# A change to a kernel

A Trainium2 kernel in raw Bass. Each change is traced through the code before it is run; then its result is given, and at the end why.

## The inputs

The reference program's inputs, by name, type and shape:

~~~text
x: float32 [64, 32, 256]
ctx_512: float32 [64, 257, 64]
L0_xattn_Wq: float32 [256, 256]
L0_xattn_Wkv_expand: float32 [512, 64]
L0_xattn_Wout: float32 [256, 256]
L0_attn_g_norm: float32 [256]
L0_attn_Wq: float32 [256, 2048]
L0_attn_Wkv: float32 [256, 256]
L0_attn_Wout: float32 [2048, 256]
L0_attn_g_out: float32 [256]
L0_ffn_Wr: float32 [16, 256]
L0_ffn_br: float32 [16]
L0_ffn_W1: float32 [1024, 256]
L0_ffn_W2: float32 [256, 1024]
L1_xattn_Wq: float32 [2048, 256]
L1_xattn_w_kc_q: float32 [16, 128, 192]
L1_xattn_w_kc_kv: float32 [16, 128, 64]
L1_xattn_W_qr: float32 [16, 192, 64]
L1_xattn_W_kr: float32 [16, 64, 64]
L1_xattn_Wo: float32 [256, 2048]
L1_attn_Wq: float32 [16, 256, 16]
L1_attn_bq: float32 [16, 16]
L1_attn_Wk: float32 [4, 256, 16]
L1_attn_bk: float32 [4, 16]
L1_attn_Wv: float32 [4, 256, 16]
L1_attn_bv: float32 [4, 16]
L1_ffn_router_w: float32 [256, 8]
L1_ffn_gate_w: float32 [8, 256, 512]
L1_ffn_up_w: float32 [8, 256, 512]
L1_ffn_down_w: float32 [8, 512, 256]
~~~

## The kernel

This version passes the check below. Parts that the changes do not touch are left out, as marked.

~~~python
import concourse.bass as bass
from concourse import mybir
from contextlib import ExitStack
F32 = mybir.dt.float32
BF16 = mybir.dt.bfloat16
I32 = mybir.dt.int32
U32 = mybir.dt.uint32
ALU = mybir.AluOpType
ACT = mybir.ActivationFunctionType
X_AXIS = mybir.AxisListType.X
P = 128
BATCH, SEQ, DIM = 64, 32, 256
KEYS, CTX = 257, 64
TOKENS = BATCH * SEQ
TILES = TOKENS // P
TB = P // SEQ
KC = DIM // P
# ... lines 18 to 20 left out
PER = HEADS // GROUPS
# ... lines 22 to 47 left out
        self.engine, self.semaphore, self.per = engine, semaphore, per
# ... lines 49 to 57 left out
def run_steps(engine, step, first, last, full_from, full_to, unroll=2, tiles=TILES):
    def alone(i):
        step(i, i % 2, lambda d: 0 <= i + d < tiles)
    for i in range(first, full_from):
        alone(i)
    count = (full_to - full_from + 1) // unroll * unroll
    with engine.Fori(full_from, full_from + count - unroll + 1, unroll) as r:
        for k in range(unroll):
            step(r + k if k else r, (full_from + k) % 2, lambda d: True)
    for i in range(full_from + count, last + 1):
        alone(i)
def row(tensor, t):
    return tensor[:, bass.ds(t, 1), :].rearrange("p a n -> p (a n)")
class Moments:
# ... lines 72 to 84 left out
    def roots(self, engine, semaphore, eps, scale=1.0, tiles=range(TILES), x=None, fresh=None):
# ... lines 86 to 115 left out
    def apply(self, t, x, out):
        return self.nc.vector.tensor_scalar(out, x, row(self.moments, t)[:, 0:1], self.factors[:, bass.ds(t, 1)],
# ... lines 118 to 163 left out
def wait_count(engine, semaphore, count):
    if not isinstance(count, int) or count > 0:
        engine.wait_ge(semaphore, count)
def small_attention(nc, name, scope, moments, x_sb, consts, ident, ident16, causal16, made, loaded, cross, w,
# ... lines 168 to 177 left out
    q_blocks = sb("q_blocks", [P, KC, PER, P])
# ... lines 179 to 181 left out
    v_stage = [nc.dram_tensor(f"{name}_v_stage{u}", (P, own, block_w), F32, kind="Internal").ap() for u in range(2)]
# ... lines 183 to 207 left out
    with nc.Block() as block:
# ... lines 209 to 254 left out
        def _(pe):
# ... lines 256 to 297 left out
            def scores(t):
# ... lines 299 to 308 left out
                for m in range(KC):
                    for b in range(TB):
                        for p in range(2):
                            half = slice(64 * p, 64 * p + 64)
                            rows = slice(b * SEQ, (b + 1) * SEQ)
                            last = nc.tensor.matmul(ps_scores[rows, 512 * p + m * P:512 * p + (m + 1) * P], kT[half, m, rows],
                                                    q_blocks[half, m, :, rows], start=False, stop=True, skip_group_check=True)
# ... lines 316 to 375 left out
            run_steps(pe, step, -2, TILES + 1 if cross else TILES, 2, TILES - 3)
# ... lines 377 to 379 left out
        def _(act):
# ... lines 381 to 419 left out
            def queries_out(t):
                act.wait_ge(q1_made, t + 1)
                for r in range(PER):
                    last = nc.scalar.activation(q_blocks[:, 1, r, :], ps_qm[1], ACT.Identity, bias=q1_bias[:, r:r + 1],
# ... lines 424 to 442 left out
            run_steps(act, step, -2, TILES + 1 if cross else TILES, 2, TILES - 3)
        @block.vector
        def _(dve):
# ... lines 446 to 458 left out
            def queries_out(t):
                dve.wait_ge(q_made, t + 1)
                mask = consts[:, C_QMASK:C_QMASK + PER]
                if cross:
                    last = nc.vector.tensor_tensor(q_blocks[:, :, :, :],
                                                   ps_q[:, 0:DIM].rearrange("p (m n) -> p m n", m=KC).unsqueeze(2).to_broadcast([P, KC, PER, P]),
                                                   mask.unsqueeze(1).unsqueeze(3).to_broadcast([P, KC, PER, P]), ALU.mult)
                else:
                    last = nc.vector.scalar_tensor_tensor(
                        out=q_blocks[:, 0, :, :], in0=ps_qm[0].unsqueeze(1).to_broadcast([P, PER, P]),
# ... lines 469 to 546 left out
            run_steps(dve, step, -2, TILES + 1, 2, TILES - 3)
# ... lines 548 to 592 left out
def shared_key_attention(nc, name, scope, moments, x_sb, consts, ident, loaded, wq, wkv, wo, g_out, latent_keys, ctx_d, tables_d):
# ... lines 594 to 634 left out
    with nc.Block() as block:
# ... lines 636 to 642 left out
        def _(pe):
# ... lines 644 to 739 left out
            run_steps(pe, step, -2, TILES - 1, 2, TILES - 3)
            keep_busy(5, ps_q[1])
        @block.scalar
        def _(act):
# ... lines 744 to 796 left out
            run_steps(act, step, -2, TILES, 2, TILES - 3)
        @block.vector
        def _(dve):
# ... lines 800 to 889 left out
            run_steps(dve, step, -2, TILES + 1, 2, TILES - 3)
def block_routed_ffn(nc, name, scope, moments, x_sb, consts, ident, loaded, wr, br, w1, w2, sel16, background=None):
# ... lines 892 to 911 left out
    with nc.Block() as block:
# ... lines 913 to 915 left out
        def _(pe):
# ... lines 917 to 978 left out
            run_steps(pe, step, -1, TILES, 2, TILES - 2)
        @block.scalar
        def _(act):
# ... lines 982 to 1000 left out
            run_steps(act, step, -1, TILES - 1, 2, TILES - 2)
        @block.vector
        def _(dve):
# ... lines 1004 to 1047 left out
            run_steps(dve, step, -2, TILES, 2, TILES - 3)
# ... lines 1049 to 1208 left out
class RopedKeys:
    SLOTS = CTX // 8
    ROW = SLOTS * CTX
    def __init__(self, nc, sem, wide, narrow):
# ... lines 1213 to 1216 left out
        self.kv = [narrow[:, u * self.ROW:(u + 1) * self.ROW].rearrange("p (j d) -> p j d", d=CTX) for u in range(2)]
        self.kT_d = nc.dram_tensor("roped_kT", (TILES, CTX, TB * 256), F32, kind="Internal").ap()
        self.kv_d = nc.dram_tensor("roped_kv", (TILES, P, self.ROW), F32, kind="Internal").ap()
        self.s = {n: sem(n) for n in "kT_in0 kT_in1 kv_in0 kv_in1".split()}
    def load_kT(self, sp, t, u):
        for odd in range(2):
            sp.dma_start(self.kT[u][64 * odd:64 * odd + 64, :, :].rearrange("p b n -> p (b n)"),
                         self.kT_d[bass.ds(t, 1), :, :].rearrange("a p n -> (a p) n")).then_inc(self.s[f"kT_in{u}"], 16)
    def load_kv(self, sp, t, u):
        sp.dma_start(self.kv[u].rearrange("p j d -> p (j d)"), self.kv_d[bass.ds(t, 1), :, :].rearrange("a p n -> (a p) n"))\
          .then_inc(self.s[f"kv_in{u}"], 16)
class RopedKeysMaker:
    def __init__(self, nc, sb, sem, keys):
        self.nc, self.keys = nc, keys
        row = keys.ROW
# ... lines 1232 to 1297 left out
def latent_attention(nc, name, scope, moments, x_sb, consts, ident, latent_keys, last_roped, a_w, b_w, lastT, background=None):
# ... lines 1299 to 1301 left out
    slots = latent_keys.SLOTS
# ... lines 1303 to 1306 left out
    xnT_d = [nc.dram_tensor(f"{name}_xnT{u}", (KC, TB, SEQ, P), F32, kind="Internal").ap() for u in range(2)]
# ... lines 1308 to 1323 left out
    inverse_d = nc.dram_tensor(f"{name}_inverse_rows", (TB, 2, DIM), F32, kind="Internal").ap()
# ... lines 1325 to 1336 left out
    with nc.Block() as block:
        @block.sync
        def _(sp):
# ... lines 1340 to 1342 left out
            def last(t, u):
# ... lines 1344 to 1346 left out
                for b in range(TB):
                    sp.dma_start(kv_last[u][SEQ * b:SEQ * b + 1, :], last_roped[bass.ds(t * TB + b, 1), :])\
# ... lines 1349 to 1365 left out
            run_steps(sp, step, 0, TILES, 3, TILES - 1)
# ... lines 1367 to 1397 left out
        def _(pe):
# ... lines 1399 to 1521 left out
            run_steps(pe, step, -2, TILES, 3, TILES - 3)
            nc.tensor.matmul(ps_s[0][:, 0:512], ident, consts[:, 0:512], start=True, stop=True)
        @block.scalar
        def _(act):
# ... lines 1526 to 1540 left out
            def cols_out(t, u):
# ... lines 1542 to 1544 left out
                nc.scalar.copy(last_cols[u][:, :], lastT[:, bass.ds(t * TB, TB + SEQ)]).then_inc(s["cols_ready"], 1)
# ... lines 1546 to 1580 left out
            run_steps(act, step, -2, TILES, 2, TILES - 3)
        @block.vector
        def _(dve):
# ... lines 1584 to 1685 left out
                    statistics(t - 1)
            run_steps(dve, step, -2, TILES, 2, TILES - 3)
EXPERTS, INNER = 8, 512
SLOTS = TILES + EXPERTS - 1
C_PROB, ROW = DIM, DIM + 1
EARLY, LATE = range(0, 8), range(8, TILES)
MIDDLE, FINAL = range(8, TILES - 2), range(TILES - 2, TILES)
def attention_and_experts(nc, name, scope, moments, x_sb, consts, ident, ident16, causal16, loaded, w, router_w, spare, room,
                          gate_w, up_w, down_w, load_pool, got_gates, got_f, out):
    sb, pb, sem = scope(name)
    vd = HD + 1
    fc = INNER // P
    flat = TILES * EXPERTS
    per_spare = TILES // 3 + 1
    xn = sb("xn", [P, DIM])
    xnT = [sb(f"xnT{u}", [P, KC, P]) for u in range(2)]
    tried = sb("tried", [P, 1])
    q_blocks = sb("q_blocks", [P, KC, PER, P])
    q1_bias = sb("q1_bias", [P, PER])
    kT = sb("kT", [P, KC, P])
    v_rows = [sb(f"v_rows{u}", [P, GROUPS, vd]) for u in range(2)]
    v_blocks = [sb(f"v_blocks{u}", [P, TB, PER, GROUPS, vd]) for u in range(2)]
    v_stage = [nc.dram_tensor(f"{name}_v_stage{u}", (P, GROUPS * vd), F32, kind="Internal").ap() for u in range(2)]
    scores_sb = sb("scores", [P, HEADS * SEQ])
    shifted = sb("shifted", [P, HEADS, SEQ])
    exps = sb("exps", [P, HEADS * SEQ])
    expsT = sb("expsT", [P, HEADS * SEQ])
    top = sb("top", [P, HEADS])
    inverse = sb("inverse", [P, HEADS])
    outs = sb("outs", [P, HEADS, HD])
    rowT = [sb(f"rowT{u}", [P, KC, P]) for u in range(2)]
    negated_mean = sb("negated_mean", [P, TILES])
    averaging, centred_w = sb("averaging", [P, P]), sb("centred_w", [P, KC, EXPERTS])
    ones16, before16 = sb("ones16", [P, P], BF16), sb("before16", [P, P], BF16)
    count_rows, count_tiles, count_p = sb("count_rows", [P, P], I32), sb("count_tiles", [P, TILES], I32), sb("count_p", [P, 1], I32)
    of_row, of_tile, of_p = sb("of_row", [P, P]), sb("of_tile", [P, TILES]), sb("of_p", [P, 1])
    route_exps, denominator, score = (sb(n, [P, TILES, EXPERTS]) for n in ("route_exps", "denominator", "score"))
    scaled_logits = sb("scaled_logits", [P, TILES, EXPERTS])
    own16 = sb("own16", [P, TILES + 1, EXPERTS], BF16)
    best, best_rank, prob = sb("best", [P, TILES]), sb("best_rank", [P, TILES]), sb("prob", [P, TILES])
    over = sb("over", [P, EXPERTS, TILES])
    needed, base, ends = sb("needed", [P, EXPERTS]), sb("base", [P, EXPERTS]), sb("ends", [P, EXPERTS])
    lower = sb("lower", [P, EXPERTS, EXPERTS])
    places, placed = sb("places", [P, TILES, EXPERTS]), sb("placed", [P, TILES, EXPERTS])
    position, position_int = sb("position", [P, TILES]), sb("position_int", [P, TILES], I32)
    split_int, split = sb("split_int", [P, 2, TILES], I32), sb("split", [P, 2, TILES])
    row_hot = sb("row_hot", [P, TILES, P], BF16)
    slot_hot = sb("slot_hot", [P, TILES, SLOTS], BF16)
    token_hot = sb("token_hot", [P, TILES, 2, SLOTS], BF16)
    token_sum, token = sb("token_sum", [P, SLOTS]), sb("token", [P, SLOTS], U32)
    passed = sb("passed", [P, SLOTS, EXPERTS])
    slot_sum, slot_expert = sb("slot_sum", [P, SLOTS]), sb("slot_expert", [P, SLOTS], I32)
    normed = nc.dram_tensor("normed", (TOKENS, ROW), F32, kind="Internal").ap()
# ... lines 1739 to 1744 stand in the diff
    ps_T, ps_q, ps_pT, ps_o = pb("ps_T"), pb("ps_q"), pb("ps_pT"), pb("ps_o")
    ps_kv, ps_scores = pb("ps_kv", 1024), pb("ps_scores", 1024)
    ps_k, ps_v = [ps_kv[:, 0:P], ps_kv[:, P:2 * P]], ps_kv[:, 512:512 + GROUPS * HD]
    ps_qm = [ps_q[:, 0:P], ps_T[:, DIM:DIM + P]]
    o_view = ps_o[:, 0:GROUPS * PER * vd].rearrange("p (h d) -> p h d", d=vd)
    ps_rowT = [ps_kv[:, 0:DIM], ps_kv[:, 512:512 + DIM]]
    ps_logits, ps_rank, ps_token = ps_q[:, 0:flat], ps_pT[:, 0:flat + EXPERTS], ps_o[:, 0:2 * SLOTS]
    ps_x, ps_h, ps_y = ps_T, ps_pT, ps_o
    ps_mean = ps_o[:, 0:EXPERTS]
    ps_g, ps_u = [ps_scores[:, 0:512], ps_scores[:, 512:1024]], [ps_kv[:, 0:512], ps_kv[:, 512:1024]]
    names = ("blank xn_ready turned xnT_ready kv_made q0_made q1_made q0_ready q1_ready bias_made k_ready v_ready v_staged v_in0 v_in1 "
             "scores_made scores_out shifted_ready exps_ready exps_turned expsT_ready o_made o_ready x_ready taken "
# ... lines 1757 to 1763 stand in the diff
        buffer = spare[t // per_spare][:, 0:per_spare * ROW].rearrange("p (t n) -> p t n", n=ROW)
        return buffer[:, t % per_spare, first:last]
    def spare_of(n):
        tiles = range(n * per_spare, min((n + 1) * per_spare, TILES))
        return tiles, spare[n][:, 0:len(tiles) * ROW].rearrange("p (t n) -> p t n", n=ROW)
    def wait_rows(engine, t):
        if t in EARLY:
            engine.wait_ge(s["early_rows"], t + 1)
        else:
            engine.wait_ge(s["late_rows"], t - LATE.start + 1)
    with nc.Block() as block:
        @block.sync
        def _(sp):
            sp.wait_ge(s["blank"], 4)
            for t in range(TILES):
                u = t % 2
                sp.wait_ge(s["v_ready"], t + 1)
                wait_count(sp, s[f"v_in{u}"], 64 * (t // 2))
                sp.dma_start(v_stage[u], v_rows[u][:, :, :].rearrange("p g d -> p (g d)")).then_inc(s["v_staged"], 16)
                sp.wait_ge(s["v_staged"], 16 * t + 16)
                wait_count(sp, s["o_made"], t - 1)
                for r in range(PER):
                    sp.dma_start(v_blocks[u][SEQ * r:SEQ * r + SEQ, :, r, :, :].rearrange("k b g d -> k b (g d)"),
                                 v_stage[u].rearrange("(b k) n -> k b n", b=TB)).then_inc(s[f"v_in{u}"], 16)
            out_tiles = out.rearrange("(t p) n -> p t n", p=P)
            for first, last in ((0, 12), (12, TILES)):
                sp.wait_ge(s["x_ready"], last)
                sp.dma_start(out_tiles[:, first:last, :], x_sb[:, first:last, :]).then_inc(s["out_stored"], 16)
            normed_tiles = normed.rearrange("(t p) n -> p t n", p=P)
            for n in range(3):
                tiles, buffer = spare_of(n)
                wait_rows(sp, tiles[-1])
                if n == 1:
# ... lines 1797 to 1802 stand in the diff
            def normalise(t):
                if t == TILES - 1:
                    pool.wait_ge(s["dve_roots"], Moments.LAST_LINKS)
                wait_count(pool, s["turned"], t)
                g.tensor_scalar(xn[:, :], x_sb[:, t, :], moments.moments[:, t, 0:1], moments.factors[:, t:t + 1],
                                ALU.subtract, ALU.mult).then_inc(s["xn_ready"], 1)
            def add_outputs(t):
                pool.wait_ge(s["o_ready"], t + 1)
                g.tensor_tensor(x_sb[:, t, :], x_sb[:, t, :], outs[:, :, :].rearrange("p h d -> p (h d)"), ALU.add)\
                 .then_inc(s["x_ready"], 1)
            def early_row(t):
                pool.wait_ge(s["early_roots"], Moments.POOL_LINKS)
                g.tensor_scalar(rows(t), x_sb[:, t, :], moments.moments[:, t, 0:1], moments.factors[:, t:t + 1],
                                ALU.subtract, ALU.mult).then_inc(s["early_rows"], 1)
            normalise(0)
            g.memset(averaging[:, :], 1.0 / DIM).then_inc(s["averaging_ready"], 1)
            for u in range(2):
                g.memset(v_blocks[u][:, :, :, :, :], 0.0).then_inc(s["blank"], 1)
                g.memset(v_rows[u][:, :, HD], 1.0).then_inc(s["blank"], 1)
            loads = load_pool(pool)
            for t in range(1, TILES + POOL_LEAD - 1):
                if t < TILES:
                    normalise(t)
                if t <= EXPERTS:
                    next(loads)
                    next(loads)
                if t == 3:
                    g.iota(count_rows[:, :], [[1, P]], 0, 0).then_inc(s["counted"], 1)
                    g.iota(count_tiles[:, :], [[1, TILES]], -TILES, 0).then_inc(s["counted"], 1)
                    g.iota(count_p[:, :], [[1, 1]], 0, 1).then_inc(s["counted"], 1)
                    g.memset(ones16[:, :], 1.0).then_inc(s["tables16"], 1)
                    g.memset(own16[:, TILES, :], 0.0).then_inc(s["tables16"], 1)
                    for u in range(2):
                        g.memset(x_in[u][:, :], 0.0).then_inc(s["x_in_clear"], 1)
                if t >= POOL_LEAD:
                    add_outputs(t - POOL_LEAD)
                if t - POOL_LEAD == 10:
                    pool.wait_ge(s["early_stats"], 1)
                    pool.wait_ge(s["xn_ready"], len(EARLY))
                    moments.pool_roots(pool, s["early_roots"], EPS_LN, 1.0, EARLY)
            for t in EARLY:
                early_row(t)
            pool.wait_ge(s["late_roots"], Moments.MANY_LINKS)
            m = slice(LATE.start, LATE.stop)
            g.tensor_tensor(negated_mean[:, m], moments.moments[:, m, 0], moments.factors[:, m], ALU.mult).then_inc(s["mean_ready"], 1)
            pool.wait_ge(s["mean_ready"], 1)
            g.tensor_scalar(negated_mean[:, m], negated_mean[:, m], -1.0, None, ALU.mult).then_inc(s["mean_ready"], 1)
            def gather(j):
                g.indirect_dma_start(x_in[j % 2][:, :], None, normed, bass.IndirectOffsetOnAxis(token[:, j:j + 1], 0),
                                     bounds_check=TOKENS - 1, oob_is_err=False).then_inc(s[f"x_got{j % 2}"], 16)
            pool.wait_ge(s["x_in_clear"], 2)
            pool.wait_ge(s["normed_stored"], 16 * 3)
            pool.wait_ge(s["token_ready"], 1)
            gather(0)
            gather(1)
# ... lines 1858 to 1864 stand in the diff
                    pool.wait_ge(s["y_ready"], j - 1)
                    g.indirect_dma_start(out, bass.IndirectOffsetOnAxis(token[:, j - 2:j - 1], 0), y_out[j % 2][:, :], None,
                                         bounds_check=TOKENS - 1, oob_is_err=False, compute_op=ALU.add)\
                     .then_inc(s[f"y_stored{j % 2}"], 16)
            for u in range(2):
                pool.wait_ge(s[f"y_stored{u}"], 16 * ((SLOTS + 1 - u) // 2))
        @block.tensor
        def _(pe):
            mm = nc.tensor.matmul
            def keep_busy(products, bank):
                for n in range(products):
                    mm(bank, ident, consts[:, 0:512], start=True, stop=True)
            keep_busy(1, ps_o[:, :])
            for semaphore, n in loaded:
                pe.wait_ge(semaphore, n)
            def turn(t):
                pe.wait_ge(s["xn_ready"], t + 1)
                wait_count(pe, s["q1_ready"], t)
                for c in range(KC):
                    last = nc.tensor.transpose(ps_T[:, c * P:(c + 1) * P], xn[:, c * P:(c + 1) * P], ident)
                last.then_inc(s["turned"], 1)
            def queries(t, u):
                pe.wait_ge(s["xnT_ready"], t + 1)
                for m in range(KC):
                    for c in range(KC):
                        last = mm(ps_qm[m], w["q"][:, c, m * P:(m + 1) * P], xnT[u][:, c, :], start=(c == 0), stop=(c == KC - 1))
                    last.then_inc(s[f"q{m}_made"], 1)
            def keys_values(t, u):
                pe.wait_ge(s["xnT_ready"], t + 1)
                wait_count(pe, s["v_ready"], t)
                for m in range(KC):
                    for c in range(KC):
                        mm(ps_k[m], w["k"][:, c, m * P:(m + 1) * P], xnT[u][:, c, :], start=(c == 0), stop=(c == KC - 1))
                for c in range(KC):
                    last = mm(ps_v, xnT[u][:, c, :], w["v"][:, c, :], start=(c == 0), stop=(c == KC - 1))
                last.then_inc(s["kv_made"], 1)
            def scores(t):
                wait_count(pe, s["scores_out"], t)
                for p in range(2):
                    if p == 1:
                        pe.wait_ge(s["q0_ready"], t + 1)
                        pe.wait_ge(s["q1_ready"], t + 1)
                        pe.wait_ge(s["k_ready"], t + 1)
                    mm(ps_scores[:, 512 * p:512 * p + 256], ident16, causal16, start=True, stop=False, skip_group_check=True)
                for m in range(KC):
                    for b in range(TB):
                        for p in range(2):
                            half = slice(64 * p, 64 * p + 64)
                            of = slice(b * SEQ, (b + 1) * SEQ)
                            last = mm(ps_scores[of, 512 * p + m * P:512 * p + (m + 1) * P], kT[half, m, of],
                                      q_blocks[half, m, :, of], start=False, stop=True, skip_group_check=True)
                last.then_inc(s["scores_made"], 1)
            def turn_exps(t):
# ... lines 1918 to 1982 left out
                    turn_row(4)
                    route(3)
            run_steps(pe, step, -2, TILES, 2, TILES - 3)
            for t in range(6, TILES + 1):
                if t < TILES:
                    turn_row(t)
                route(t - 1)
            pe.wait_ge(s["scores_out"], TILES)
            keep_busy(2, ps_g[0])
            pe.wait_ge(s["own_ready"], 1)
            pe.wait_ge(s["tables16"], 3)
            own = own16[:, :, :].rearrange("p t e -> p (t e)")
            mm(ps_rank, before16[:, :], own, start=True, stop=False, skip_group_check=True)
            for t in range(TILES):
                after = TILES - t
                last = mm(ps_rank[:, (t + 1) * EXPERTS:], ones16[:, :], own16[:, t:t + 1, :].to_broadcast([P, after, EXPERTS]),
                          start=False, stop=True, skip_group_check=True)
            last.then_inc(s["ranked"], 1)
            keep_busy(6, ps_g[0])
            pe.wait_ge(s["rows_hot"], 1)
            for t in range(TILES):
                last = mm(ps_token, row_hot[:, t, :], token_hot[:, t, :, :].rearrange("p a j -> p (a j)"),
                          start=(t == 0), stop=(t == TILES - 1))
            last.then_inc(s["token_made"], 1)
            keep_busy(4, ps_g[0])
            pe.wait_ge(s["experts_ready"], 1)
            pe.wait_ge(got_gates, 16 * EXPERTS)
            pe.wait_ge(got_f, 16 * 2 * EXPERTS)
            def expert_of(j):
                return pe.value_load(slot_expert[0:1, bass.ds(j, 1)], min_val=0, max_val=EXPERTS - 1)
            def turn_x(j, u):
                pe.wait_ge(s[f"x_got{u}"], 8 * j + 16 - 8 * u)
                for c in range(KC):
                    last = nc.tensor.transpose(ps_x[:, c * P:(c + 1) * P], x_in[u][:, c * P:(c + 1) * P], ident)
                last.then_inc(s["x_turned"], 1)
            def product(u, expert, weights, to, made):
                for c in range(KC):
                    last = mm(to[u], xT[u][:, c, :], weights[:, bass.ds(expert, 1), c, :].rearrange("p a n -> p (a n)"),
                              start=(c == 0), stop=(c == KC - 1))
                last.then_inc(made, 1)
            def turn_hidden(j):
                pe.wait_ge(s["hidden_ready"], j + 1)
                for f in range(fc):
                    last = nc.tensor.transpose(ps_h[:, f * P:(f + 1) * P], hidden[:, f * P:(f + 1) * P], ident)
                last.then_inc(s["h_turned"], 1)
            def down(j, expert):
                pe.wait_ge(s["hT_ready"], j + 1)
                wait_count(pe, s["y_ready"], j)
                for f in range(fc):
                    last = mm(ps_y[:, 0:DIM], hT[:, f, :], down_w[:, bass.ds(expert, 1), f, :].rearrange("p a n -> p (a n)"),
                              start=(f == 0), stop=(f == fc - 1))
                last.then_inc(s["y_made"], 1)
# ... lines 2035 to 2051 stand in the diff
            def turned_out(t, u):
                act.wait_ge(s["turned"], t + 1)
                nc.scalar.copy(xnT[u][:, :, :], ps_T[:, 0:DIM].rearrange("p (c t) -> p c t", c=KC)).then_inc(s["xnT_ready"], 1)
            def keys_out(t):
                act.wait_ge(s["kv_made"], t + 1)
                for m in range(KC):
                    last = nc.scalar.activation(kT[:, m, :], ps_k[m], ACT.Identity, bias=w["bk"][:, m:m + 1])
                last.then_inc(s["k_ready"], 1)
            def queries_out(t):
                act.wait_ge(s["q1_made"], t + 1)
                for r in range(PER):
                    last = nc.scalar.activation(q_blocks[:, 1, r, :], ps_qm[1], ACT.Identity, bias=q1_bias[:, r:r + 1],
                                                scale=consts[:, C_QMASK + r:C_QMASK + r + 1])
                last.then_inc(s["q1_ready"], 1)
            def expsT_out(t):
                act.wait_ge(s["exps_turned"], t + 1)
                nc.scalar.copy(expsT[:, :], ps_pT[:, :]).then_inc(s["expsT_ready"], 1)
            def exponentials(t):
                act.wait_ge(s["shifted_ready"], t + 1)
                nc.scalar.activation(exps[:, :], shifted[:, :, :].rearrange("p h k -> p (h k)"), ACT.Exp).then_inc(s["exps_ready"], 1)
            def rowT_out(t):
                act.wait_ge(s["row_turned"], t + 1)
                wait_count(act, s["logits_made"], t - 1)
                nc.scalar.copy(rowT[t % 2][:, :, :], ps_rowT[t % 2].rearrange("p (c t) -> p c t", c=KC)).then_inc(s["rowT_ready"], 1)
            def late_row(t):
                nc.scalar.activation(rows(t), x_sb[:, t, :], ACT.Identity, bias=negated_mean[:, t:t + 1],
                                     scale=moments.factors[:, t:t + 1]).then_inc(s["late_rows"], 1)
            for semaphore, n in loaded:
                act.wait_ge(semaphore, n)
            act.wait_ge(s["bias_made"], 1)
            def step(i, u, live):
                if live(1):
                    queries_out(i + 1)
                if isinstance(i, int) and i == TILES - 1:
                    rowT_out(0)
                    rowT_out(1)
                if live(-1):
                    expsT_out(i - 1)
                if isinstance(i, int) and i == TILES:
                    rowT_out(5)
                if live(1):
                    keys_out(i + 1)
                if live(0):
                    exponentials(i)
                if isinstance(i, int) and i == TILES - 1:
                    rowT_out(2)
                    rowT_out(3)
                    rowT_out(4)
                if live(2):
                    turned_out(i + 2, u)
            run_steps(act, step, -2, TILES, 2, TILES - 3)
            for t in range(6, TILES):
                rowT_out(t)
            act.wait_ge(s["logits_scaled"], 1)
            nc.scalar.activation(route_exps[:, :, :], scaled_logits[:, :, :], ACT.Exp, scale=-1.0).then_inc(s["logits_ready"], 1)
            act.wait_ge(s["mean_ready"], 2)
            for t in LATE:
                late_row(t)
            def slot_step(j, u, live):
                if live(0):
# ... lines 2112 to 2118 stand in the diff
                    act.wait_ge(s["y_made"], j)
                    if not isinstance(j, int) or j >= 3:
                        act.wait_ge(s[f"y_stored{1 - u}"], 8 * (j - 1) - 8 * (1 - u))
                    nc.scalar.activation(y_out[1 - u][:, :], ps_y[:, 0:DIM], ACT.Copy, scale=slot_prob[:, bass.ds(j - 1, 1)])\
                      .then_inc(s["y_ready"], 1)
            run_steps(act, slot_step, -1, SLOTS, 3, SLOTS - 2, 2, SLOTS)
        @block.vector
        def _(dve):
            v = nc.vector
            of_max, of_inverse = Link(dve, s["dve_max"], 1), Link(dve, s["dve_inverse"], 1)
            moments.roots(dve, s["dve_roots"], EPS_LN, 1.0, LAST, x_sb)
            for semaphore, n in loaded:
                dve.wait_ge(semaphore, n)
            v.tensor_scalar(q1_bias[:, :], consts[:, C_QMASK:C_QMASK + PER], w["bq"][:, 1:2], None, ALU.mult).then_inc(s["bias_made"], 1)
            v.tensor_copy(before16[:, :], consts[:, C_BEFORE:C_BEFORE + P]).then_inc(s["tables16"], 1)
            def queries_out(t):
                dve.wait_ge(s["q0_made"], t + 1)
                v.scalar_tensor_tensor(out=q_blocks[:, 0, :, :], in0=ps_qm[0].unsqueeze(1).to_broadcast([P, PER, P]),
                                       scalar=w["bq"][:, 0:1], in1=consts[:, C_QMASK:C_QMASK + PER].unsqueeze(2).to_broadcast([P, PER, P]),
                                       op0=ALU.add, op1=ALU.mult).then_inc(s["q0_ready"], 1)
            def values_out(t, u):
                dve.wait_ge(s["kv_made"], t + 1)
                wait_count(dve, s["v_staged"], 16 * (t - 1))
                v.tensor_tensor(v_rows[u][:, :, 0:HD], ps_v.rearrange("p (g d) -> p g d", g=GROUPS),
                                w["bv"][:, :].rearrange("p (g d) -> p g d", g=GROUPS), ALU.add).then_inc(s["v_ready"], 1)
            def centre_weights():
                dve.wait_ge(s["mean_made"], 1)
                v.tensor_tensor(centred_w[:, :, :], router_w[:, :, :], ps_mean.unsqueeze(1).to_broadcast([P, KC, EXPERTS]),
                                ALU.subtract).then_inc(s["centred"], 1)
            def outs_ready(t):
                dve.wait_ge(s["o_made"], t + 1)
                of_inverse.tile(t)
                of_inverse(v.reciprocal(inverse[:, :], o_view[:, :, HD]))
                of_inverse.end()
                wait_count(dve, s["x_ready"], t)
                v.tensor_tensor(outs[:, :, :], o_view[:, :, 0:HD], inverse[:, :].unsqueeze(2).to_broadcast([P, HEADS, HD]),
                                ALU.mult).then_inc(s["o_ready"], 1)
            def statistics(t):
                dve.wait_ge(s["x_ready"], t + 1)
                last = moments.take(t, row(x_sb, t))
                if isinstance(t, int) and t >= TILES - 3:
                    last.then_inc(s["taken"], 1)
            def scores_turned(t):
                dve.wait_ge(s["scores_made"], t + 1)
                wait_count(dve, s["shifted_ready"], t)
                for p in range(2):
                    last = v.transpose(scores_sb[:, p * 256:(p + 1) * 256], ps_scores[:, 512 * p:512 * p + 256])
                last.then_inc(s["scores_out"], 1)
            def shift(t):
                dve.wait_ge(s["scores_out"], t + 1)
                view = scores_sb[:, :].rearrange("p (h k) -> p h k", h=HEADS)
                of_max.tile(t)
                of_max(v.reduce_max(top[:, :], view, axis=X_AXIS))
# ... lines 2172 to 2202 left out
            run_steps(dve, step, -2, TILES, 2, len(EARLY) + 1)
# ... lines 2204 to 2213 left out
            wide = [P, TILES, EXPERTS]
            dve.wait_ge(s["logits_made"], TILES)
            dve.wait_ge(s["early_roots"], Moments.POOL_LINKS)
            v.tensor_tensor(scaled_logits[:, :, :], ps_logits.rearrange("p (t e) -> p t e", t=TILES),
                            moments.factors[:, :].unsqueeze(2).to_broadcast(wide), ALU.mult).then_inc(s["logits_scaled"], 1)
            dve.wait_ge(s["logits_ready"], 1)
            link(v.tensor_scalar(denominator[:, :, :], route_exps[:, :, :], -1.0, -1.0, ALU.mult, ALU.add))
            link(v.reduce_max(best[:, :], denominator[:, :, :], axis=X_AXIS))
            link(v.tensor_tensor(score[:, :, :], denominator[:, :, :], best[:, :].unsqueeze(2).to_broadcast(wide), ALU.is_equal))
            link(v.tensor_tensor(score[:, :, :], score[:, :, :],
                                 consts[:, C_RANKS:C_RANKS + EXPERTS].unsqueeze(1).to_broadcast(wide), ALU.mult))
            link(v.reduce_max(best_rank[:, :], score[:, :, :], axis=X_AXIS))
            v.tensor_tensor(own16[:, 0:TILES, :], score[:, :, :], best_rank[:, :].unsqueeze(2).to_broadcast(wide), ALU.is_equal)\
             .then_inc(s["own_ready"], 1)
            v.reciprocal(prob[:, :], best[:, :]).then_inc(s["prob_ready"], 1)
            dve.wait_ge(s["prob_ready"], 1)
            for n in range(3):
                tiles, buffer = spare_of(n)
                v.tensor_scalar(buffer[:, :, C_PROB], prob[:, tiles.start:tiles.stop], -1.0, None, ALU.mult).then_inc(s["prob_ready"], 1)
            dve.wait_ge(s["ranked"], 1)
            square, total = [P, EXPERTS, TILES], ps_rank[:, flat:flat + EXPERTS]
            link(v.tensor_tensor(over[:, :, :], total.unsqueeze(2).to_broadcast(square),
                                 consts[:, C_STEPS:C_STEPS + TILES].unsqueeze(1).to_broadcast(square), ALU.is_gt))
            link(v.reduce_sum(needed[:, :], over[:, :, :], axis=X_AXIS))
            link(v.tensor_tensor(lower[:, :, :], needed[:, :].unsqueeze(1).to_broadcast([P, EXPERTS, EXPERTS]),
                                 consts[:, C_LOWER:C_LOWER + 256].rearrange("p (i j) -> p i j", i=16)[:, 0:EXPERTS, 0:EXPERTS], ALU.mult))
            link(v.reduce_sum(base[:, :], lower[:, :, :], axis=X_AXIS))
            link(v.scalar_tensor_tensor(out=places[:, :, :], in0=base[:, :].unsqueeze(1).to_broadcast(wide), scalar=float(P),
                                        in1=ps_rank[:, 0:flat].rearrange("p (t e) -> p t e", t=TILES), op0=ALU.mult, op1=ALU.add))
            dve.wait_ge(s["own_ready"], 1)
            link(v.tensor_tensor(placed[:, :, :], places[:, :, :], own16[:, 0:TILES, :], ALU.mult))
            link(v.reduce_sum(position[:, :], placed[:, :, :], axis=X_AXIS))
            link(v.tensor_copy(position_int[:, :], position[:, :]))
            v.tensor_scalar(split_int[:, 0, :], position_int[:, :], P - 1, None, ALU.bitwise_and)
            link(v.tensor_scalar(split_int[:, 1, :], position_int[:, :], 7, None, ALU.logical_shift_right))
            link(v.tensor_copy(split[:, :, :], split_int[:, :, :]))
            dve.wait_ge(s["tables_ready"], 3)
            of_slot = [P, TILES, SLOTS]
            link(v.tensor_tensor(slot_hot[:, :, :], split[:, 1, :].unsqueeze(2).to_broadcast(of_slot),
                                 consts[:, C_SLOT:C_SLOT + SLOTS].unsqueeze(1).to_broadcast(of_slot), ALU.is_equal))
            v.tensor_tensor(token_hot[:, :, 0, :], slot_hot[:, :, :], of_tile[:, :].unsqueeze(2).to_broadcast(of_slot), ALU.mult)
            v.tensor_scalar(token_hot[:, :, 1, :], slot_hot[:, :, :], of_p[:, 0:1], None, ALU.mult)
            of_rows = [P, TILES, P]
            v.tensor_tensor(row_hot[:, :, :], split[:, 0, :].unsqueeze(2).to_broadcast(of_rows),
                            of_row[:, :].unsqueeze(1).to_broadcast(of_rows), ALU.is_equal).then_inc(s["rows_hot"], 1)
            slot = [P, SLOTS, EXPERTS]
            link(v.tensor_tensor(ends[:, :], base[:, :], needed[:, :], ALU.add))
            link(v.tensor_tensor(passed[:, :, :], ends[:, :].unsqueeze(1).to_broadcast(slot),
                                 consts[:, C_SLOT:C_SLOT + SLOTS].unsqueeze(2).to_broadcast(slot), ALU.is_le))
            link(v.reduce_sum(slot_sum[:, :], passed[:, :, :], axis=X_AXIS))
            v.tensor_scalar(slot_expert[:, :], slot_sum[:, :], float(EXPERTS - 1), None, ALU.min).then_inc(s["experts_ready"], 1)
            dve.wait_ge(s["token_made"], 1)
            link(v.tensor_copy(token_sum[:, :], ps_token[:, SLOTS:2 * SLOTS]))
# ... lines 2267 to 2276 stand in the diff
                if live(0):
# ... lines 2278 to 2284 stand in the diff
    def release_semaphores():
        nc.clear_and_free_semaphores(of_phase)
        of_phase.clear()
        nc.all_engine_barrier()
    with outer:
        def scope(name, stack=outer):
            def sb(n, shape, dt=F32):
                return stack.enter_context(nc.sbuf_tensor(f"{name}_{n}", shape, dt))
            def pb(n, width=512, dt=F32):
                return stack.enter_context(nc.psum_tensor(f"{name}_{n}", [P, width], dt))
            def sem(n):
                semaphore = nc.alloc_semaphore(f"{name}_{n}")
                if stack is not outer:
                    of_phase.append(semaphore)
                return semaphore
            return sb, pb, sem
        sb, pb, sem = scope("all")
        x_sb = sb("x", [P, TILES, DIM])
        consts = sb("consts", [P, C_ALL])
        ident16 = sb("ident16", [P, P], BF16)
        causal16 = sb("causal16", [P, HEADS * SEQ // 2], BF16)
        ident = consts[:, C_IDENT:C_IDENT + P]
        moments = Moments(nc, sb, consts)
        c_r = sb("c_r", [P, KC, 16])
        c_br = sb("c_br", [P, 16])
        c_1 = sb("c_1", [P, KC, 1024])
        c_2 = sb("c_2", [P, 8, DIM])
        sel16 = sb("sel16", [48, 1024], BF16)
        got_c = sem("got_c")
        d_a = sb("d_a", [P, KC, HEADS * DC])
        d_b = sb("d_b", [P, HEADS // 2, DIM])
        lastT = sb("lastT", [P, BATCH + SEQ])
        last_roped = nc.dram_tensor("last_roped", (BATCH, CTX), F32, kind="Internal").ap()
        got_d = sem("got_d")
        e_q = sb("e_q", [P, KC, DIM])
        e_k = sb("e_k", [P, KC, DIM])
        e_v = sb("e_v", [P, KC, GROUPS * HD])
        e_bias = {n: sb(f"e_{n}", [P, KC]) for n in ("bq", "bk")}
        e_bias["bv"] = sb("e_bv", [P, GROUPS * HD])
        bv_row = nc.dram_tensor("bv_row", (1, GROUPS * HD), F32, kind="Internal").ap()
        bv_laid = sem("bv_laid")
        f_r = sb("f_r", [P, KC, EXPERTS])
        got_e = sem("got_e")
        got_gates, got_f = sem("got_gates"), sem("got_f")
        latent_keys = RopedKeys(nc, lambda n: sem(f"keys_{n}"), c_1[:, :, :], c_2[:, :, :])
        era1 = outer.enter_context(ExitStack())
        sb1, _, _ = scope("w", era1)
        a_q = sb1("a_q", [P, KC, DIM])
        a_kv = sb1("a_kv", [P, 1, 2 * DIM])
        a_o = sb1("a_o", [P, KC, DIM])
        ctx32 = sb1("ctx32", [P, TILES, P])
        b_q = sb1("b_q", [P, KC, HEADS * DH])
# ... lines 2337 to 2461 left out
def kernel(**inputs):
# ... lines 2463 to 2504 left out
    for name, v in laid.items():
        v = _np.ascontiguousarray(v)
        arrays[f"in_{name}"] = v
        drams[name] = nc.dram_tensor(f"in_{name}", v.shape, _mybir.dt.from_np(v.dtype), kind="ExternalInput").ap()
    out = nc.dram_tensor("out", (TOKENS, DIM), _mybir.dt.float32, kind="ExternalOutput").ap()
# ... lines 2510 to 2512 left out
~~~

## The check

Each version is built for the chip and then run in the instruction-level simulator with its race detector on. The run must end, and the outputs must be finite and agree with the reference within bounds. A version can fail by a data race, a semaphore race, a deadlock, NaN or inf, wrong values, a read of memory that it has not written, or a refusal by the build. The simulator fills memory that was never written with NaN and refuses most reads of bytes that still belong to an earlier tile. The race detector takes semaphore waits and drains, with what follows from them, as order. Queue order serves between TensorE's matmuls and transposes, except in the row-tile case below; on another engine it does not order a compute instruction's write after an earlier compute instruction's read, whatever the distance. It also counts as data races, when nothing orders them, two engines on one PSUM bank and 32-partition quadrant, reads included; two matmuls from different row tiles of one tiling mode into one bank and quadrant; and two Pool instructions in which different Q7 cores both read or both write the same 16 partitions, the cores being counted from each operand's start partition. A wait on an engine's compute instruction covers its earlier compute instructions. Most reads of SBUF or PSUM bytes last written under another tensor's name are refused, padding included.

## Change 1, to the kernel above

~~~diff
--- before.py
+++ after.py
@@ -1739,6 +1739,9 @@
     x_in = [sb(f"x_in{u}", [P, ROW]) for u in range(2)]
     slot_prob = sb("slot_prob", [P, SLOTS])
     xT = [sb(f"xT{u}", [P, KC, P]) for u in range(2)]
+    by_pe = 3
+    x_blocks = q_blocks[:, 0, 0:KC, :].rearrange("p c t -> p (c t)")
+    x_d = [nc.dram_tensor(f"{name}_slot_x{u}", (KC, TB, SEQ, P), F32, kind="Internal").ap() for u in range(2)]
     silu, hidden = room[:, 0:INNER], room[:, INNER:2 * INNER]
     hT = room[:, 2 * INNER:3 * INNER].rearrange("p (f t) -> p f t", f=fc)
     y_out = [room[:, 3 * INNER + u * DIM:3 * INNER + (u + 1) * DIM] for u in range(2)]
@@ -1757,7 +1760,7 @@
              "dve_roots dve_max dve_inverse early_stats middle_stats early_roots late_roots mean_ready averaging_ready mean_made centred "
              "early_rows late_rows row_turned rowT_ready logits_made logits_scaled logits_ready tables16 counted tables_ready "
              "dve_route own_ready ranked prob_ready rows_hot token_made token_ready experts_ready "
-             "out_stored normed_stored x_in_clear x_got0 x_got1 prob_kept x_turned xT_ready gated lifted silu_ready "
+             "out_stored normed_stored x_in_clear x_got0 x_got1 x_blocked x_out xT_in0 xT_in1 prob_kept x_turned xT_ready gated lifted silu_ready "
              "hidden_ready h_turned hT_ready y_made y_ready y_stored0 y_stored1").split()
     s = {n: sem(n) for n in names}
     def rows(t, first=0, last=DIM):
@@ -1797,6 +1800,17 @@
                     wait_rows(sp, EARLY[-1])
                 sp.wait_ge(s["prob_ready"], n + 2)
                 sp.dma_start(normed_tiles[:, tiles.start:tiles.stop, :], buffer).then_inc(s["normed_stored"], 16)
+            for j in range(by_pe, SLOTS):
+                u = j % 2
+                sp.wait_ge(s["x_blocked"], j - by_pe + 1)
+                if j >= by_pe + 2:
+                    sp.wait_ge(s[f"xT_in{u}"], 16 * ((j - by_pe) // 2))
+                for n in range(TB):
+                    sp.dma_start(x_d[u][:, :, :, SEQ * n:SEQ * n + SEQ].rearrange("c k d j -> d (c k) j"),
+                                 x_blocks[SEQ * n:SEQ * n + SEQ, :].rearrange("d (n j) -> d n j", j=SEQ)).then_inc(s["x_out"], 16)
+                sp.wait_ge(s["x_out"], 64 * (j - by_pe + 1))
+                sp.wait_ge(s["lifted"], j - 1)
+                sp.dma_start(xT[u][:, :, :], x_d[u].rearrange("c k d n -> (k d) c n")).then_inc(s[f"xT_in{u}"], 16)
         @block.gpsimd
         def _(pool):
             g = nc.gpsimd
@@ -1858,7 +1872,10 @@
             pool.wait_ge(s["out_stored"], 32)
             for j in range(SLOTS + 2):
                 if j + 2 < SLOTS:
-                    pool.wait_ge(s["x_turned"], j + 1)
+                    if j < by_pe:
+                        pool.wait_ge(s["x_turned"], j + 1)
+                    else:
+                        pool.wait_ge(s["x_blocked"], j - by_pe + 1)
                     pool.wait_ge(s["prob_kept"], j + 1)
                     gather(j + 2)
                 if j >= 2:
@@ -2035,17 +2052,20 @@
             def slot_step(j, u, live):
                 if live(0):
                     expert = expert_of(j)
-                    pe.wait_ge(s["xT_ready"], j + 1)
+                    if isinstance(j, int) and j < by_pe:
+                        pe.wait_ge(s["xT_ready"], j + 1)
+                    else:
+                        pe.wait_ge(s[f"xT_in{u}"], 8 * j - 16 + 8 * u)
                     product(u, expert, gate_w, ps_g, s["gated"])
                 if live(-1):
                     turn_hidden(j - 1)
-                if live(1):
+                if isinstance(j, int) and j + 1 < by_pe:
                     turn_x(j + 1, 1 - u)
                 if live(0):
                     product(u, expert, up_w, ps_u, s["lifted"])
                 if live(-1):
                     down(j - 1, expert_of(j - 1))
-            run_steps(pe, slot_step, -1, SLOTS, 1, SLOTS - 2, 2, SLOTS)
+            run_steps(pe, slot_step, -1, SLOTS, by_pe, SLOTS - 2, 2, SLOTS)
         @block.scalar
         def _(act):
             nc.scalar.activation(tried[:, :], ident[:, 0:1], ACT.Exp)
@@ -2112,7 +2132,7 @@
                     act.wait_ge(s["gated"], j + 1)
                     wait_count(act, s["hidden_ready"], j)
                     nc.scalar.activation(silu[:, :], ps_g[u], ACT.Silu).then_inc(s["silu_ready"], 1)
-                if live(1):
+                if isinstance(j, int) and j + 1 < by_pe:
                     act.wait_ge(s["x_turned"], j + 2)
                     nc.scalar.copy(xT[1 - u][:, :, :], ps_x[:, 0:DIM].rearrange("p (c t) -> p c t", c=KC)).then_inc(s["xT_ready"], 1)
                 if live(-1):
@@ -2267,10 +2287,16 @@
             link(v.scalar_tensor_tensor(out=token_sum[:, :], in0=ps_token[:, 0:SLOTS], scalar=float(P), in1=token_sum[:, :],
                                         op0=ALU.mult, op1=ALU.add))
             v.tensor_scalar(token[:, :], token_sum[:, :], float(TOKENS), None, ALU.add).then_inc(s["token_ready"], 1)
+            def keep_prob(j, u):
+                dve.wait_ge(s[f"x_got{u}"], 8 * j + 16 - 8 * u)
+                v.tensor_copy(slot_prob[:, bass.ds(j, 1)], x_in[u][:, C_PROB:ROW]).then_inc(s["prob_kept"], 1)
+            def block_x(j, u):
+                wait_count(dve, s["x_out"], 64 * (j - by_pe))
+                v.transpose(x_blocks, x_in[u][:, 0:DIM]).then_inc(s["x_blocked"], 1)
             def slot_step(j, u, live):
-                if live(0):
-                    dve.wait_ge(s[f"x_got{u}"], 8 * j + 16 - 8 * u)
-                    v.tensor_copy(slot_prob[:, bass.ds(j, 1)], x_in[u][:, C_PROB:ROW]).then_inc(s["prob_kept"], 1)
+                if isinstance(j, int) and j == 0:
+                    keep_prob(0, 0)
+                    keep_prob(1, 1)
                 if live(-1):
                     dve.wait_ge(s["h_turned"], j)
                     v.tensor_copy(hT[:, :, :], ps_h[:, :].rearrange("p (f t) -> p f t", f=fc)).then_inc(s["hT_ready"], 1)
@@ -2278,7 +2304,11 @@
                     dve.wait_ge(s["silu_ready"], j + 1)
                     dve.wait_ge(s["lifted"], j + 1)
                     v.tensor_tensor(hidden[:, :], silu[:, :], ps_u[u], ALU.mult).then_inc(s["hidden_ready"], 1)
-            run_steps(dve, slot_step, 0, SLOTS, 1, SLOTS - 1, 2, SLOTS)
+                if live(2):
+                    keep_prob(j + 2, u)
+                if live(2) and (not isinstance(j, int) or j + 2 >= by_pe):
+                    block_x(j + 2, u)
+            run_steps(dve, slot_step, 0, SLOTS, by_pe, SLOTS - 3, 2, SLOTS)
 def program(nc, d, out):
     outer = ExitStack()
     of_phase = []
~~~

### Trace

1. Hunks in diff order.
 - Hunk 1: `by_pe = 3`; `x_blocks`, a [128, 256] view of `q_blocks[:, 0, 0:2, :]`; two DRAM tensors `x_d[u]` of (2, 4, 32, 128).
 - Hunk 2: semaphores `x_blocked`, `x_out`, `xT_in0`, `xT_in1`.
 - Hunk 3: an SP loop over slots 3..22, with four stores into `x_d[u]` and one load into `xT[u]`.
 - Hunk 4: Pool's gather waits `x_blocked` in place of `x_turned` from j = 3.
 - Hunk 5: PE waits `xT_in{u}` from slot 3, `turn_x` only for slots 0..2, loop start 1 -> 3.
 - Hunk 6: ACT copies `xT` only for slots 0..2.
 - Hunks 7 and 8: DVE `keep_prob` and `block_x` run two slots ahead; loop 3..SLOTS-3.

2. Constants: TILES = 16, SLOTS = 23, KC = 2, TB = 4, SEQ = 32. The scores product's `q_blocks[half, m, :, of]` fills 128 columns from PER x 32, so PER = 4 and `0:KC` is in range. The view's two dims are contiguous, so "p (c t)" merges. No SBUF or PSUM is added.

3. Is the data layout right? `v.transpose` works on 32x32 blocks, which the Trainium skill states for VectorE. So x_blocks[32n+d, 32m+j] = x_in[32n+j, 32m+d], with m = 4c+k. The store puts it at x_d[c, k, d, 32n+j]. In the destination, c has stride 16384 and k 4096, so "(c k)" merges; both sides are [32, 8, 32]. The load's "(k d) c n" has k stride 4096 and d stride 128, which merges since 32 x 128 = 4096. Then xT[32k+d, c, t] = x[t, 128c+32k+d], exactly what the PE transpose plus ACT copy gave. Four stores, n = 0..3, cover all 128 columns, so no unwritten DRAM is loaded. Partitions are stepped only in dim 0 on the SBUF side.

4. Operands: the transpose reads fp32 SBUF columns 0..255 of a 257-wide row and writes fp32 SBUF, one tensor input. The DMAs are plain fp32 on SP, last dim contiguous. All legal.

5. Earlier owners of the `x_blocks` bytes: DVE's `queries_out` wrote them and PE's `scores` read them. DVE waited `scores_made` for every tile and later `token_made`, so block_x(3) follows both. The tensor name is the same. ACT's half is index 1, untouched.

6. Can block_x(j) overwrite `x_blocks` under a store? It waits `x_out` >= 64(j-3). Slot 3: count 0, skipped. Slot 4: 64, all four stores of slot 3. Slot 5 (register, r = 3): 128, stores of 3 and 4. Slot 22: 1216 = 19 x 64. Stores of slot j need `x_blocked` >= j-2, which comes after this wait, so a partial mix of increments cannot reach the total. SP's own wait, 64(j-2), also takes full totals only. The shared semaphore is sound.

7. `x_d[u]` reuse: j = 5 waits `xT_in1` >= 16 (load of slot 3); j = 6 waits `xT_in0` >= 16 (slot 4); j = 22 waits 16*(19//2) = 144, nine loads, slots 4..20. Each earlier load has landed before its bytes are stored over. The load itself waits `x_out`'s full total, as DMA order needs by the Trainium skill's DMA page: one queue does not order dependent DMAs.

8. `xT[u]` reuse: load j waits `lifted` >= j-1, i.e. the up product of slot j-2, with its gate product earlier on PE. Slot 3 writes `xT[1]`, last written by ACT for slot 1; PE waited `xT_ready` >= 2 before those products, so the write-write order follows too. Slot 4 takes `xT[0]` after slot 2's lift. PE's wait 8j-16+8u: j=3 gives 16, j=4 16, j=5 32, j=21 160, j=22 160. Odd slots 3..21 are ten and even slots 4..22 are ten, so counts agree. Load j+2 cannot increment before PE's wait for j, since it needs `lifted` of j.

9. Loops. PE: alone -1..2, count = 19//2*2 = 18, loop 3..20, alone 21..23; u = (3+k)%2 matches parity. `turn_x` runs at j = -1, 0, 1 for slots 0, 1, 2, and ACT copies at the same j, three `x_turned` and three `xT_ready`. ACT's copy of slot 2 into `xT[0]` follows `x_turned` 3, issued after up(0) on PE. DVE: alone 0..2, loop 3..20 (j+2 up to 22), alone 21..23 with `live(2)` false. `keep_prob` covers 0, 1, then 2..22; `block_x` 3..22, since j = 0 fails `j + 2 >= by_pe`. Column index 22 is within 23.

10. Gather overwriting `x_in`: gather(j+2) follows slot j's readers. For j < 3 these are `turn_x` (`x_turned` j+1) and `keep_prob`. For j >= 3 the `x_blocked` value j-2 is exactly block_x(j)'s increment. Last gather, j = 20, needs 18 of 20. `x_got{u}` waits: slot 2 gives 32, slot 3 gives 32, slot 22 gives 192 = 12 gathers; the next gather on that parity needs `prob_kept`, so no mixing. block_x has no wait of its own for the gather, but `keep_prob` of the same slot stands just before it on DVE and waits.

11. Does ACT still see `slot_prob`? It waits `y_made` j, which follows `hT_ready` j, issued on DVE after keep_prob(j-1). Ordered.

12. Is there a cycle from DVE running ahead? Step 0: keep_prob(2) needs gather(2), which needs `x_turned` 1 and `prob_kept` 1: present. Step 1: gather(3) needs turn_x(1) (PE step 0) and keep_prob(1). Step 2: keep_prob(4) needs turn_x(2) (PE step 1); block_x(4) needs slot 3's stores, gated only by `x_blocked` 1. Step 3: hidden(3) needs `lifted` 4, hence load 3, which needs `lifted` 2. keep_prob(5) needs gather(5), after Pool's scatter(0) with `y_ready` 1. Middle step j: block_x(j+2) needs SP past load j, gated by `lifted` j-1; keep_prob(j+2) needs Pool past `y_ready` j-2, slot j-3's output, and ACT's `y_stored` waits lie further back. Every edge goes to finished work. Tail: SP's j = 22 wants `lifted` 21, reached at slot 20.

13. SP reaches its new loop after the `normed` stores, which precede any gather. All final DMAs are waited: loads by PE, stores by SP. Four more semaphores: the total cannot be formed from the printed lines, growth is small.

14. Weighing: no failing place was found. The riskiest new access is the load into `xT[u]` over bytes PE reads, closed by `sp.wait_ge(s["lifted"], j - 1)`; next is the single `x_blocks`, closed by the `x_out` wait in `block_x`. The forecast is that the version will pass.

Verdict before the run: it passes the check (chance of passing: 89 in 100).

### Result

The version passed the check.

## Why change 1 passed

A near version failed with a data race:

~~~text
RaceCondition: Single-core race (core 0)
WRITE(attn1_x_in0) without proper synchronization with prior op READ(attn1_x_in0) which is DVE instruction #1759, but this WRITE is only synchronized with DVE instructions through #1757. The current op is SDMA packets on SWDGE queue 0 (qPoolDynamic) engines 0,1,2,3,4,5,6,7,8,9,10,11,12,13,14,15 (#30 on engine 0).
Prior Instruction I-9142 : DVE TensorCopy wait:S[attn1_x_got0]>=32 out=[dt.float32@attn1_slot_prob_set+2:[[23, 128], [1, 1]]] in=[dt.float32@attn1_x_in0_set+256:[[257, 128], [1, 1]]]  update:S[attn1_prob_kept]++1
[cut]
~~~

From that version to this one:

~~~diff
--- before.py
+++ after.py
@@ -2295,6 +2295,7 @@
                 v.transpose(x_blocks, x_in[u][:, 0:DIM]).then_inc(s["x_blocked"], 1)
             def slot_step(j, u, live):
-                if isinstance(j, int) and j < by_pe:
-                    keep_prob(j, u)
+                if isinstance(j, int) and j == 0:
+                    keep_prob(0, 0)
+                    keep_prob(1, 1)
                 if live(-1):
                     dve.wait_ge(s["h_turned"], j)
@@ -2304,6 +2305,7 @@
                     dve.wait_ge(s["lifted"], j + 1)
                     v.tensor_tensor(hidden[:, :], silu[:, :], ps_u[u], ALU.mult).then_inc(s["hidden_ready"], 1)
+                if live(2):
+                    keep_prob(j + 2, u)
                 if live(2) and (not isinstance(j, int) or j + 2 >= by_pe):
-                    keep_prob(j + 2, u)
                     block_x(j + 2, u)
             run_steps(dve, slot_step, 0, SLOTS, by_pe, SLOTS - 3, 2, SLOTS)
~~~

Slot order in `prob_kept` is the fragile place. Pool issues `gather(j + 2)` into `x_in[j % 2]` after `pool.wait_ge(s["prob_kept"], j + 1)`. That count protects slot j's read only if the increments come in slot order. Here they do: step 0 runs `keep_prob(0, 0)` and `keep_prob(1, 1)`, and every later call is `keep_prob(j + 2, u)` under `live(2)`, giving 0, 1, 2, 3 up to 22.

The near version ran `keep_prob(j, u)` for j below `by_pe` and `keep_prob(j + 2, u)` from step 1 on, so its order was 0, 1, 3, 2, 4. The third increment was then slot 3's. `gather(4)`, which waits for 3, could write `x_in0` before slot 2's copy had read it. The message shows exactly that read: a TensorCopy of `attn1_x_in0` waiting `attn1_x_got0` >= 32, which is 8*2+16 for slot 2. The write is on `qPoolDynamic` and ordered only through #1757, short of #1759.

`x_turned` >= 3 covers only the PE reader. From Pool's j = 3, `x_blocked` also follows the same slot's `keep_prob`. The deciding rule, that a count orders only the increments it has reached, comes from the code and the message.

On a chip. No chip run of this version is shown, and a pass in the simulator leaves that open.

The trace in hindsight. The forecast was right. Step 9 decided it, with "`keep_prob` covers 0, 1, then 2..22", and step 10 used it: the gather after slot j waits for that slot's readers. Step 10 does not say that the count depends on slot order; step 9's list supplies it. Step 5 leans on left-out lines for every tile's `scores_made` wait on DVE, though the printed `token_made` wait comes after the scores on PE. Step 13 could not total the semaphores. The pass settles both doubts for the simulator and build, as it does step 12's deadlock question.

To carry over. When a change moves a counted read several loop steps ahead, list the increments in program order across prologue and loop, and check that the n-th one belongs to the slot whose buffer the n-th wait releases.
